# A change to a kernel

A Trainium2 kernel in raw Bass. Each change is traced through the code before it is run; then its result is given, and at the end why.

## The inputs

From the reference program:

~~~python
kernel_name = 'mk_hybrid_d1_jaxref_r4_8a3b77'
~~~

The reference program's inputs, by name, type and shape:

~~~text
L0_attn_a_x: float32 [8, 1024, 256]
L0_attn_a_Wq: float32 [256, 256]
L0_attn_a_Wk: float32 [256, 256]
L0_attn_a_Wv: float32 [256, 256]
L0_attn_a_Wo: float32 [256, 256]
L0_attn_b_maa_x: float32 [256]
L0_attn_b_maa_w: float32 [256]
L0_attn_b_maa_k: float32 [256]
L0_attn_b_maa_v: float32 [256]
L0_attn_b_maa_r: float32 [256]
L0_attn_b_maa_g: float32 [256]
L0_attn_b_maa_w1: float32 [256, 160]
L0_attn_b_maa_w2: float32 [5, 32, 256]
L0_attn_b_Wr: float32 [256, 256]
L0_attn_b_Wk: float32 [256, 256]
L0_attn_b_Wv: float32 [256, 256]
L0_attn_b_Wo: float32 [256, 256]
L0_attn_b_gate_w1: float32 [256, 64]
L0_attn_b_gate_w2: float32 [64, 256]
L0_attn_b_time_decay: float32 [256]
L0_attn_b_decay_w1: float32 [256, 64]
L0_attn_b_decay_w2: float32 [64, 256]
L0_attn_b_u: float32 [4, 64]
L0_attn_b_ln_g: float32 [256]
L0_attn_b_ln_b: float32 [256]
L0_ffn_w_gate: int32 [768, 256]
L0_ffn_w_up: int32 [768, 256]
L0_ffn_w_down: int32 [256, 768]
~~~

## The kernel

This version passes the check below. Parts that the changes do not touch are left out, as marked.

~~~python
import concourse.bass as bass
from concourse import mybir
from contextlib import ExitStack
NB, T, D = 8, 1024, 256
NT = T // 128
HALF = 512
NC = D // 128
NH, DH = 16, 16
HG = 4
NG = NH // HG
HID = 768
NM = HID // 128
DMIX, NMIX = 32, 5
DLOW = 64
WH = 64
# ... lines 16 to 20 left out
LEVELS = 7
# ... lines 22 to 45 left out
def psum_plan():
    p = []
    def add(kind, n, who):
# ... lines 49 to 100 left out
PLAN = psum_plan()
NTH = {(kind, i): n for n, (kind, i, _) in enumerate(PLAN)}
_seen = {"act": 0, "dve": 0}
RANK = []
# ... lines 105 to 107 left out
def build(nc, x_in, w_at, cs, b_vec, b_mat, ffn_w, consts, out, stop_after=None):
# ... lines 109 to 112 left out
    with ctx:
# ... lines 114 to 116 left out
        def sem(name):
            s = ctx.enter_context(nc.semaphore(name))
            sems.append(s)
            return s
# ... lines 121 to 123 left out
        xn = attn[:, :, :, :].rearrange("p i g t -> p i (g t)")[:, :, 0:D]
# ... lines 125 to 137 left out
        lng = sb("lng", [128, 2, D])
# ... lines 139 to 155 left out
        gmv = sb("gmv", [128, 2, 8, 2])
        grs = sb("grs", [128, 2, 8])
# ... lines 158 to 160 left out
        at = [0]
        def take(n, dt=f32, first=None):
            if first is not None:
                at[0] = first
            a = arena[:, at[0]:at[0] + n]
            at[0] += n
            assert at[0] <= ARENA, at[0]
            return a if dt == f32 else a.bitcast(dt)
# ... lines 169 to 183 left out
        at[0] = 0
# ... lines 185 to 189 left out
        wlow = part("wlow", [128, 1, 2 * NC * HID + NM * D])
        wgul = wlow[:, 0, 0:2 * NC * HID].rearrange("p (c n) -> p c n", c=NC)
        wdl = wlow[:, 0, 2 * NC * HID:].rearrange("p (m n) -> p m n", m=NM)
        tb = take(1024).rearrange("p (f t) -> p f t", f=2)
        ub = take(1024).rearrange("p (f t) -> p f t", f=2)
        hb = take(1024).rearrange("p (f t) -> p f t", f=2)
        def ct(a):
            return a.rearrange("p (c t) -> p c t", c=NC)
        xx_f = take(2048, f32, 0)
        xx, zT = ct(xx_f), ct(xx_f)
        xxx_f = take(2048)
        xxx, kn = ct(xxx_f), xxx_f.rearrange("p (c n i) -> p c n i", c=NC, n=NT)
        lora_f = take(2048)
        lora, S = ct(lora_f), lora_f[:, 0:1024].rearrange("p (c n j) -> p c n j", c=NC, n=NT)
        xf_f = take(4096)
        xf = xf_f.rearrange("p (b c t) -> p b c t", b=2, c=NC)
        A = xf_f.rearrange("p (c n h t) -> p c n h t", c=NC, n=NT, h=2)
        th = take(1024)
        wdec = ct(take(2048))
        kk = ct(take(2048))
        ku = ct(take(2048))
# ... lines 211 to 217 stand in the diff
        s_w = sem("weights_loaded")
        s_cast = sem("weights_cast")
        s_zero = sem("consts_zeroed")
        s_split = sem("weights_split")
        s_low = sem("weights_low_stored")
        s_flag = sem("flag_moved")
        filled = sem("psum_filled")
        act_emptied = sem("act_emptied")
        dve_emptied = sem("dve_emptied")
        x_loaded = [sem(f"x_loaded{i}") for i in (0, 1)]
        arena_set = sem("arena_set")
# ... lines 229 to 252 left out
        x_high = [sem("x_high1"), sem("x_high3")]
        h_high = [sem("h_high1"), sem("h_high3")]
        h_low = [sem("h_low1"), sem("h_low3")]
        wlow_loaded = [sem("wlow_loaded1"), sem("wlow_loaded3")]
        xx_done = sem("xx_done")
# ... lines 258 to 264 stand in the diff
        q_updated = sem("q_updated")
        k_updated = sem("k_updated")
        s_zeroed = sem("s_zeroed")
        s_chain = sem("s_chain")
        gn_stat = sem("gn_stat")
        gn_aggr = sem("gn_aggr")
        gn_eps = sem("gn_eps")
        gn_rstd = sem("gn_rstd")
        gn_lng = sem("gn_lng")
        gn_chain = sem("gn_chain")
        stored = sem("stored")
        emptied = {"act": act_emptied, "dve": dve_emptied}
        def bank(kind, i):
            return PB[NTH[kind, i] % RING]
        def wait_filled(eng, kind, i):
            eng.wait_ge(filled, NTH[kind, i] + 1)
        def wait_emptied(eng, kind, i):
            n = NTH[kind, i]
            eng.wait_ge(emptied[PLAN[n][2]], RANK[n])
        def wait_bank(eng, kind, i):
            n = NTH[kind, i] - RING
            if n >= 0:
                eng.wait_ge(emptied[PLAN[n][2]], RANK[n])
        NW = 2 * NC * HID + NM * D
        WF_AT = 22 * 1024
        with nc.Block() as block:
            @block.sync
            def _(sp):
                def load(dst, src):
                    sp.dma_start(dst, src).then_inc(s_w, 16)
                for k, w in enumerate(w_at[0:3]):
                    load(wqkv[:, :, D * k:D * k + D], w.rearrange("(c p) n -> p c n", p=128))
# ... lines 297 to 301 left out
                for k in range(4):
                    load(bm[:, :, D * k:D * k + D], b_mat[k].rearrange("(c p) n -> p c n", p=128))
# ... lines 304 to 312 left out
                for k in range(2):
                    load(lng[:, k, :], b_vec[1 + k].partition_broadcast(128))
# ... lines 315 to 338 left out
            def _(dve):
# ... lines 340 to 342 left out
                gate, up = (wf[:, NC * HID * r:NC * HID * (r + 1)].rearrange("p (c n) -> p c n", c=NC) for r in (0, 1))
# ... lines 344 to 350 left out
                dve.tensor_tensor(wgul[:, :, 0:HID], gate, wgu[:, :, 0:HID].bitcast(f32), ALU.subtract).then_inc(s_split, 1)
# ... lines 352 to 364 left out
        with nc.Fori(0, NB) as b:
            with nc.Block() as block:
                @block.sync
                def _(sp):
# ... lines 369 to 372 left out
                    for m in (0, 1):
                        heads = slice(8 * m, 8 * m + 8)
# ... lines 375 to 406 left out
                def _(pool):
# ... lines 408 to 411 left out
                    def ln_scale(k, f):
                        pool.wait_ge(ln_aggr[k], 4 * f + 4)
                        v = mv[:, 4 * f:4 * f + 4, 1:2].rearrange("p i a -> p (i a)")
                        pool.tensor_scalar(v, v, 1e-5, 1.0, ALU.add, ALU.mult).then_inc(ln_eps[k], 1)
# ... lines 416 to 440 left out
                    def ffn(s):
                        for e in range(2 * NM):
                            f, m = e // NM, e % NM
                            cols = slice(HALF * f, HALF * f + HALF)
# ... lines 445 to 447 left out
                    def over_sums(g):
                        for f in (0, 1):
# ... lines 450 to 452 left out
                            pool.tensor_tensor(a, a, sumT[:, f, :].rearrange("p (i t) -> p i t", i=4),
                                               ALU.mult).then_inc(attn_normed, 1)
# ... lines 455 to 460 left out
                        if g and u == NORM_AT:
                            over_sums(g - 1)
                    over_sums(NG - 1)
                    ln_scale(1, 0)
                    ln_scale(1, 1)
# ... lines 466 to 475 stand in the diff
                        a = xf[:, n // 4 % 2, c, HALF * f:HALF * f + HALF]
                        pool.tensor_tensor(a, a, xT[:, c, 1 + HALF * f:1 + HALF * f + HALF], ALU.add).then_inc(mix_added, 1)
                    wait_emptied(pool, "w", 3)
                    src, at_, n = wdec, 0, 512
                    for l in range(LEVELS):
# ... lines 481 to 484 left out
                        pool.tensor_tensor(dst, s2[:, :, :, 0], s2[:, :, :, 1], ALU.mult).then_inc(tot_done, 1)
                        src, at_, n = dst, at_ + n, n // 2
                    wait_filled(pool, "vb", 3)
                    pool.memset(A, 0.0).then_inc(a_zeroed, 1)
                    pool.memset(S[:, :, 0, :], 0.0).then_inc(s_zeroed, 1)
                    for l in range(LEVELS):
                        m = 1 << l
                        tm = wdec if l == 0 else tot[:, :, 1024 - 1024 // (m // 2) // 1:1024 - 1024 // m // 1 + 0]
                        for c in range(NC):
                            wait_filled(pool, "level", 4 * l + 2 * c + 1)
                            kv = kk[:, c, :].rearrange("p (n a m) -> p n a m", a=2, m=m)[:, :, 0, :]
                            w = tm[:, c, :].rearrange("p (n a) -> p n a", a=2)[:, :, 1:2].broadcast_to([128, 512 // m, m])
                            if l:
                                pool.wait_ge(k_updated, 2 * (l - 1) + c + 1)
                            pool.tensor_tensor(kv, kv, w, ALU.mult).then_inc(k_updated, 1)
                    for n in range(4):
                        pool.wait_ge(gn_aggr, 8 * n + 8)
                        v = gmv[:, n % 2, :, 1:2].rearrange("p i a -> p (i a)")
                        pool.tensor_scalar(v, v, 0.00064, 1.0, ALU.add, ALU.mult).then_inc(gn_eps, 1)
                        pool.wait_ge(gn_eps, n + 1)
                        pool.tensor_tensor(grs[:, n % 2, :], v, half_neg[:, :], ALU.pow).then_inc(gn_rstd, 1)
                        pool.wait_ge(gn_rstd, n + 1)
                        pool.wait_ge(gn_lng, n + 1)
                        z = xn[:, 2 * n:2 * n + 2, :]
                        zh = z.rearrange("p i (h j) -> p i h j", j=WH)
                        r = grs[:, n % 2, :].rearrange("p (i h a) -> p i h a", i=2, a=1).broadcast_to([128, 2, 4, WH])
                        pool.tensor_tensor(zh, zh, r, ALU.mult).then_inc(gn_chain, 1)
                        pool.wait_ge(gn_chain, 3 * n + 1)
                        pool.tensor_tensor(z, z, lng[:, 1:2, :].broadcast_to([128, 2, D]), ALU.add).then_inc(gn_chain, 1)
                        pool.wait_ge(gn_chain, 3 * n + 2)
                        pool.tensor_tensor(z, z, gt[:, 2 * n:2 * n + 2, :], ALU.mult).then_inc(gn_chain, 1)
                    ln_scale(3, 0)
                    ln_scale(3, 1)
                    ffn(1)
                @block.scalar
                def _(act):
                    def copy_xT(k, ns=range(4)):
                        for n in ns:
                            f, c = n // 2, n % 2
                            wait_filled(act, f"ln{k}", n)
                            act.activation(xT[:, c, 1 + HALF * f:1 + HALF * f + HALF], bank(f"ln{k}", n)[:, :],
                                           ACT.Copy).then_inc(act_emptied, 1)
                    copy_xT(0)
                    def mid(e):
                        act.wait_ge(rem_done, e + 1)
                        m, f, q = e // 4, e // 2 % 2, e % 2
                        act.activation(spl[:, m, q, 1, HALF * f:HALF * f + HALF].rearrange("p (a n) -> p a n", a=2),
                                       ta[e % 4], ACT.Copy).then_inc(mid_done, 1)
                    def high(e):
                        m, f, q = e // 4, e // 2 % 2, e % 2
                        act.wait_ge(roped, e + 1)
                        act.activation(spl[:, m, q, 0, HALF * f:HALF * f + HALF].rearrange("p (a n) -> p a n", a=2),
                                       ta[e % 4], ACT.Copy).then_inc(hi_done, 1)
                        if e % 4:
                            mid(e - 1)
                    def v_out(n):
                        wait_filled(act, "v", n)
                        act.activation(vp[:, 2 * n:2 * n + 2, :, 0:DH],
                                       bank("v", n)[:, :].rearrange("p (i h d) -> p i h d", i=2, h=NH),
                                       ACT.Copy).then_inc(act_emptied, 1)
# ... lines 545 to 553 left out
                    def pv_out(g):
                        act.wait_ge(pv_units, (g + 1) * len(UNITS))
                        for f in (0, 1):
                            act.activation(attn[:, 4 * f:4 * f + 4, g, :],
                                           PB[6 + f][:, :].rearrange("p (i t) -> p i t", i=4),
                                           ACT.Copy).then_inc(pv_copied, 1)
# ... lines 560 to 574 left out
                    def ffn(k, s):
                        def x_parts(ns):
                            for n in ns:
                                f, c = n // 2, n % 2
                                wait_filled(act, f"ln{k}", n)
                                act.activation(xh[:, c, HALF * f:HALF * f + HALF], bank(f"ln{k}", n)[:, :],
                                               ACT.Copy).then_inc(x_high[s], 1)
                        def h_part(e):
                            f, m = e // NM, e % NM
                            wait_emptied(act, f"gu{k}", 2 * e + 1)
                            act.activation(hh[:, m, HALF * f:HALF * f + HALF], hb[:, e % 2, :],
                                           ACT.Copy).then_inc(h_high[s], 1)
# ... lines 587 to 610 left out
                                           ACT.Tanh).then_inc(act_emptied, 1)
                    for n in range(4):
                        c, f = n % 2, n // 2
                        w = wdec[:, c, HALF * f:HALF * f + HALF]
                        wait_filled(act, "w", n)
# ... lines 616 to 627 stand in the diff
                        act.activation(gt[:, 2 * n:2 * n + 2, :], bank("g", n)[:, :].rearrange("p (i n) -> p i n", i=2),
                                       ACT.Copy).then_inc(act_emptied, 1)
                    for n in range(4):
                        c, f = n % 2, n // 2
                        wait_filled(act, "k", n)
                        act.activation(kk[:, c, HALF * f:HALF * f + HALF], bank("k", n)[:, :],
                                       ACT.Copy).then_inc(act_emptied, 1)
                    for n in range(4):
                        wait_filled(act, "vb", n)
                        act.activation(vt[:, 2 * n:2 * n + 2, :], bank("vb", n)[:, :].rearrange("p (i n) -> p i n", i=2),
                                       ACT.Copy).then_inc(act_emptied, 1)
                    for n in range(4):
                        wait_filled(act, "kt", n)
                        act.activation(kn[:, n // 2, 4 * (n % 2):4 * (n % 2) + 4, :],
                                       bank("kt", n)[:, :].rearrange("p (n i) -> p n i", n=4),
                                       ACT.Copy).then_inc(act_emptied, 1)
                    for n in range(4):
                        f, c = n // 2, n % 2
                        wait_filled(act, "zt", n)
                        act.activation(zT[:, c, HALF * f:HALF * f + HALF], bank("zt", n)[:, :],
                                       ACT.Copy).then_inc(act_emptied, 1)
                    ffn(3, 1)
                @block.vector
                def _(dve):
                    def ln_tile(k, i):
                        dve.bn_stats(stats[:, i, :], xres[:, i, :]).then_inc(ln_stat[k], 1)
                    def ln_half(k, f):
# ... lines 655 to 659 left out
                        for i in range(4 * f, 4 * f + 4):
                            dve.tensor_scalar(xn[:, i, :], xres[:, i, :], mv[:, i, 0:1], rstd[:, i:i + 1],
                                              ALU.subtract, ALU.mult).then_inc(ln_out[k], 1)
                    def residual(kind, n, s, scale=None):
                        wait_filled(dve, kind, n)
                        a = xres[:, 2 * n:2 * n + 2, :].rearrange("p i c -> p (i c)")
                        if scale is None:
                            dve.tensor_tensor(a, bank(kind, n)[:, :], a, ALU.add).then_inc(dve_emptied, 1)
                        else:
                            dve.scalar_tensor_tensor(out=a, in0=bank(kind, n)[:, :], scalar=scale, in1=a,
                                                     op0=ALU.mult, op1=ALU.add).then_inc(dve_emptied, 1)
                        dve.wait_ge(dve_emptied, RANK[NTH[kind, n]])
# ... lines 672 to 682 left out
                    def rotary(e):
# ... lines 684 to 693 left out
                        dve.tensor_tensor(main, ps, cos, ALU.mult).then_inc(dve_emptied, 1)
                        dve.wait_ge(rot_chain, 2 * e + 1)
                        dve.tensor_tensor(turned, turned, sin, ALU.mult).then_inc(rot_chain, 1)
                        wait_emptied(dve, "qk", e)
                        dve.wait_ge(rot_chain, 2 * e + 2)
                        dve.tensor_tensor(main, main, turned, ALU.add).then_inc(roped, 1)
                    for e in range(8):
                        rotary(e)
                    def max_piece(g, k):
                        h, (i, s0, n, col) = max_item_of(k)
                        wait_filled(dve, "max", g * NPC + k)
                        dve.reduce_max(mxp[:, g % 2, h, col:col + 1], bank("max", g * NPC + k)[:, 0:n],
                                       axis=AX.X).then_inc(dve_emptied, 1)
# ... lines 707 to 726 left out
                    def aug_out(g):
# ... lines 728 to 730 left out
                        dve.tensor_copy(augT[:, g % 2, :], bank("aug", g)[0:96, 0:64].bitcast(bf16)).then_inc(dve_emptied, 1)
                    for g in range(NG):
# ... lines 733 to 738 left out
                        dve.wait_ge(dve_emptied, RANK[NTH["max", g * NPC + NPC - 1]])
# ... lines 740 to 742 left out
                        dve.tensor_scalar(aug[:, 0, :, :], mg[:, :, 0:8], -1.0, None, ALU.mult).then_inc(aug_chain, 1)
                        dve.wait_ge(aug_chain, 6 * g + 2)
                        dve.scalar_tensor_tensor(out=af, in0=mg[:, :, 0:8], scalar=-1.0, in1=aug[:, 0, :, :],
                                                 op0=ALU.mult, op1=ALU.subtract).then_inc(aug_chain, 1)
# ... lines 747 to 756 left out
                    def x_low(k, s, ns):
                        for n in ns:
# ... lines 759 to 761 left out
                            dve.tensor_tensor(xl[:, c, cols], bank(f"ln{k}", n)[:, :], xh[:, c, cols].bitcast(f32),
                                              ALU.subtract).then_inc(dve_emptied, 1)
# ... lines 764 to 767 left out
                    def ffn(k, s):
                        def down(n):
                            residual(f"dn{k}", n, k, 0.5 * S8 * S8 * S8)
                        for e in range(2 * NM):
# ... lines 772 to 775 left out
                            dve.scalar_tensor_tensor(out=u, in0=tb[:, e % 2, :], scalar=1.0,
                                                     in1=bank(f"gu{k}", 2 * e)[:, :], op0=ALU.add,
                                                     op1=ALU.mult).then_inc(dve_emptied, 1)
                            wait_filled(dve, f"gu{k}", 2 * e + 1)
                            dve.wait_ge(dve_emptied, RANK[NTH[f"gu{k}", 2 * e]])
                            if e >= 2:
                                dve.wait_ge(h_low[s], e - 1)
                            dve.tensor_tensor(hb[:, e % 2, :], bank(f"gu{k}", 2 * e + 1)[:, :], u,
                                              ALU.mult).then_inc(dve_emptied, 1)
                            dve.wait_ge(dve_emptied, RANK[NTH[f"gu{k}", 2 * e + 1]])
# ... lines 786 to 791 left out
                    def differences(n):
                        f, c = n // 2, n % 2
                        cols = slice(HALF * f, HALF * f + HALF)
# ... lines 795 to 798 left out
                        dve.scalar_tensor_tensor(out=xxx[:, c, cols], in0=xx[:, c, cols], scalar=vec[:, 0, c:c + 1],
                                                 in1=now, op0=ALU.mult, op1=ALU.add).then_inc(xxx_done, 1)
                    def mixed(n):
                        mi, f, c = n // 4, n // 2 % 2, n % 2
                        cols = slice(HALF * f, HALF * f + HALF)
# ... lines 804 to 811 left out
                        dve.scalar_tensor_tensor(out=xf[:, mi % 2, c, cols], in0=bank("mix", n)[:, :],
                                                 scalar=vec[:, 1 + fi, c:c + 1], in1=xx[:, c, cols],
                                                 op0=ALU.add, op1=ALU.mult).then_inc(dve_emptied, 1)
# ... lines 815 to 820 left out
                    mixed(1)
                    for n in range(2, 4 * NMIX):
                        mixed(n)
                    for c in range(NC):
                        wait_emptied(dve, "k", 2 + c)
# ... lines 826 to 834 stand in the diff
                    for l in range(LEVELS):
# ... lines 836 to 856 stand in the diff
                            n = 2 * c + ch // 4
                            wait_filled(dve, "kv", n)
                            if ch:
                                dve.wait_ge(s_chain, 2 * (ch - 1) + c + 1)
                            kv = bank("kv", n)[:, WH * (ch % 4):WH * (ch % 4) + WH]
                            dve.scalar_tensor_tensor(out=S[:, c, ch + 1, :], in0=S[:, c, ch, :],
                                                     scalar=tot[:, c, 1008 + ch:1009 + ch], in1=kv,
                                                     op0=ALU.mult, op1=ALU.add).then_inc(s_chain, 1)
                            if ch in (3, NT - 2):
                                dve.wait_ge(s_chain, 2 * ch + c + 1)
                                dve.engine_nop().then_inc(dve_emptied, 1)
                    for n in range(4):
                        wait_filled(dve, "y", n)
                        if n >= 2:
                            dve.wait_ge(gn_chain, 3 * (n - 2) + 1)
                        ps = bank("y", n)[:, :].rearrange("p (a j) -> p a j", j=WH)
                        for a in range(8):
                            dve.bn_stats(gst[:, a, :], ps[:, a, :]).then_inc(gn_stat, 1)
                        dve.wait_ge(gn_stat, 8 * n + 8)
                        for a in range(8):
                            dve.bn_aggr(gmv[:, n % 2, a, :], gst[:, a, :]).then_inc(gn_aggr, 1)
                        dve.wait_ge(gn_aggr, 8 * n + 8)
                        z = xn[:, 2 * n:2 * n + 2, :]
                        dve.tensor_tensor(z.rearrange("p i (h j) -> p i h j", j=WH),
                                          bank("y", n)[:, :].rearrange("p (i h j) -> p i h j", i=2, j=WH),
                                          gmv[:, n % 2, :, 0:1].rearrange("p (i h) a -> p i h a", i=2).broadcast_to([128, 2, 4, WH]),
                                          ALU.subtract).then_inc(dve_emptied, 1)
                        dve.wait_ge(dve_emptied, RANK[NTH["y", n]])
                        dve.tensor_tensor(z, z, lng[:, 0:1, :].broadcast_to([128, 2, D]), ALU.mult).then_inc(gn_lng, 1)
                    for n in range(4):
                        if n == 3:
                            x_low(3, 1, (0, 1))
                        residual("ob", n, 2)
                    ffn(3, 1)
                @block.tensor
                def _(pe):
                    mm = pe.matmul
                    def transpose_x(k, ns=range(4)):
                        for n in ns:
                            f, c = n // 2, n % 2
                            wait_bank(pe, f"ln{k}", n)
                            for j in range(4):
                                i = 4 * f + j
                                pe.wait_ge(ln_out[k], i + 1)
                                last = pe.transpose(bank(f"ln{k}", n)[:, 128 * j:128 * j + 128],
                                                    xn[:, i, 128 * c:128 * c + 128], ident[:, :])
                            last.then_inc(filled, 1)
# ... lines 904 to 907 left out
                    def qk_item(e):
# ... lines 909 to 911 left out
                        w0 = D * q + 128 * m
                        for c in range(NC):
                            last = mm(bank("qk", e)[:, :], wqkv[:, c, w0:w0 + 128], xcols(c, f),
                                      start=(c == 0), stop=(c == NC - 1))
                        last.then_inc(filled, 1)
                    def v_item(n):
                        wait_bank(pe, "v", n)
                        for a in (0, 1):
                            for c in range(NC):
                                last = mm(bank("v", n)[:, D * a:D * a + D], xtile(c, 2 * n + a), wqkv[:, c, 2 * D:3 * D],
                                          start=(c == 0), stop=(c == NC - 1))
                        last.then_inc(filled, 1)
                    def max_item(g, k):
# ... lines 925 to 928 left out
                        diag = s0 + n == 128 * (i + 1)
# ... lines 930 to 933 left out
                        last.then_inc(filled, 1)
                    def score_item(g, k):
# ... lines 936 to 941 left out
                        mm(ps[:, 0:n], kst[0:AUG + 3, h, 128 * j:128 * j + 128], qst[0:AUG + 3, h, t0:t0 + n],
                           start=True, stop=True).then_inc(filled, 1)
# ... lines 944 to 965 left out
                    for t in range(NSC + DELAY):
# ... lines 967 to 970 left out
                        if NPC <= t < NSC + NPC and t % NPC == AUG_AT:
# ... lines 972 to 974 left out
                            pe.transpose(bank("aug", g)[0:96, 0:64].bitcast(bf16),
                                         aug[:, :, :, :].rearrange("p r h i -> p (r h i)"), identb[:, :]).then_inc(filled, 1)
# ... lines 977 to 996 left out
                    for n in range(4):
                        pe.wait_ge(attn_normed, 2 * NG - 1 + n // 2)
                        out_proj(n, 0, (NG - 1,))
                        out_proj(n, 1, range(NG)).then_inc(filled, 1)
                        if n == 2:
                            transpose_x(1, (0, 1))
                    def ffn(k, s, general):
# ... lines 1004 to 1007 left out
                        def down(n):
# ... lines 1009 to 1015 left out
                            last.then_inc(filled, 1)
                        if general:
                            pe.wait_ge(wlow_loaded[s], 16)
                        for f in (0, 1):
                            cols = slice(HALF * f, HALF * f + HALF)
                            wait_emptied(pe, f"ln{k}", 2 * f + 1)
                            for e in range(2 * NM):
# ... lines 1023 to 1027 left out
                                products(bank(f"gu{k}", 2 * NM * f + e)[:, :],
                                         [(w[:, c, rows], x[:, c, cols]) for c in range(NC)
                                          for w in ((wgu, wgul) if general else (wgu,)) for x in (xh, xl)]
                                         ).then_inc(filled, 1)
# ... lines 1032 to 1044 left out
                    def mix_item(mi, q):
# ... lines 1046 to 1049 left out
                        mm(bank("mix", n)[:, :], mw2[:, fi, 128 * co:128 * co + 128],
                           lora[:, fi // 4, HALF * f:HALF * f + HALF], start=True, stop=True).then_inc(filled, 1)
                    for n in range(4):
# ... lines 1053 to 1062 left out
                        last.then_inc(filled, 1)
                    def hidden(kind, r, w0, slot, n0):
                        for f in (0, 1):
# ... lines 1066 to 1070 left out
                            last.then_inc(filled, 1)
                    def channel_major(kind, w0, slot, n0):
                        for n in range(4):
# ... lines 1074 to 1076 left out
                            for c in range(NC):
                                last = mm(bank(kind, n)[:, :], bm[:, c, w0 + 128 * co:w0 + 128 * co + 128],
                                          xf[:, slot, c, HALF * f:HALF * f + HALF], start=(c == 0), stop=(c == NC - 1))
                            last.then_inc(filled, 1)
                    for mi in range(NMIX):
# ... lines 1082 to 1087 left out
                        if mi == 3:
                            for n in range(4):
# ... lines 1090 to 1092 left out
                                mm(bank("w", n)[:, :], low2[:, 1, 128 * co:128 * co + 128],
                                   th[:, HALF * f:HALF * f + HALF], start=True, stop=True).then_inc(filled, 1)
                            channel_major("r", 0, 0, 2)
                        if mi == 4:
                            for n in range(4):
                                wait_bank(pe, "g", n)
                                for a in (0, 1):
                                    last = mm(bank("g", n)[:, D * a:D * a + D], th[:, 128 * (2 * n + a):128 * (2 * n + a) + 128],
                                              low2[:, 0, :], start=True, stop=True)
                                last.then_inc(filled, 1)
                            channel_major("k", D, 1, 3)
                            for n in range(4):
                                pe.wait_ge(mix_added, 16 + 2 * (n // 2) + 2)
                                wait_bank(pe, "vb", n)
                                for a in (0, 1):
                                    i = 2 * n + a
                                    for c in range(NC):
                                        last = mm(bank("vb", n)[:, D * a:D * a + D], xf[:, 0, c, 128 * i:128 * i + 128],
# ... lines 1111 to 1141 stand in the diff
                        wait_bank(pe, "kt", n)
                        for a in range(4):
                            ch = 4 * (n % 2) + a
                            last = pe.transpose(bank("kt", n)[:, 128 * a:128 * a + 128], kk[:, c, 128 * ch:128 * ch + 128],
                                                ident[:, :])
                        last.then_inc(filled, 1)
                    for n in KV_ORDER:
# ... lines 1149 to 1151 left out
                        for a in range(4 if n % 2 == 0 else 3):
                            ch = 4 * (n % 2) + a
                            for h in (0, 1):
                                last = mm(bank("kv", n)[64 * h:64 * h + 64, WH * a:WH * a + WH],
                                          kn[:, c, ch, 64 * h:64 * h + 64], vt[:, ch, 128 * c + WH * h:128 * c + WH * h + WH],
# ... lines 1157 to 1163 stand in the diff
                        for a in (0, 1):
                            ch = 2 * n + a
                            for hd in range(4):
                                c, h = hd // 2, hd % 2
# ... lines 1168 to 1174 stand in the diff
                        for c in range(NC):
                            n = 2 * f + c
                            wait_bank(pe, "zt", n)
                            for j in range(4):
                                last = pe.transpose(bank("zt", n)[:, 128 * j:128 * j + 128],
                                                    xn[:, 4 * f + j, 128 * c:128 * c + 128], ident[:, :])
                            last.then_inc(filled, 1)
                        wait_emptied(pe, "zt", 2 * f + 1)
                        for n in (2 * f, 2 * f + 1):
                            wait_bank(pe, "ob", n)
                            for a in (0, 1):
                                i = 2 * n + a
                                for c in range(NC):
                                    last = mm(bank("ob", n)[:, D * a:D * a + D], zT[:, c, 128 * i:128 * i + 128],
                                              bm[:, c, 3 * D:4 * D], start=(c == 0), stop=(c == NC - 1))
                            last.then_inc(filled, 1)
# ... lines 1191 to 1238 left out
~~~

## The check

Each version is built for the chip and then run in the instruction-level simulator with its race detector on. The run must end, and the outputs must be finite and agree with the reference within bounds. A version can fail by a data race, a semaphore race, a deadlock, NaN or inf, wrong values, a read of memory that it has not written, or a refusal by the build. The simulator fills memory that was never written with NaN and refuses most reads of bytes that still belong to an earlier tile. The race detector takes semaphore waits and drains, with what follows from them, as order. Queue order serves between TensorE's matmuls and transposes, except in the row-tile case below; on another engine it does not order a compute instruction's write after an earlier compute instruction's read, whatever the distance. It also counts as data races, when nothing orders them, two engines on one PSUM bank and 32-partition quadrant, reads included; two matmuls from different row tiles of one tiling mode into one bank and quadrant; and two Pool instructions in which different Q7 cores both read or both write the same 16 partitions, the cores being counted from each operand's start partition. A wait on an engine's compute instruction covers its earlier compute instructions. Most reads of SBUF or PSUM bytes last written under another tensor's name are refused, padding included.

## Change 1, to the kernel above

~~~diff
--- before.py
+++ after.py
@@ -211,7 +211,7 @@
         tot = ct(take(2048))
         vt = take(2048).rearrange("p (i n) -> p i n", i=NT)
         gt = take(2048).rearrange("p (i n) -> p i n", i=NT)
-        qd = take(4096).rearrange("p (c h t) -> p c h t", c=NC, h=2)
+        qc = ct(take(2048))
         parts = nc.dram_tensor("parts", (2, 2, 3, DH, NH // 2, T), bf16).ap()
         wlow_dram = nc.dram_tensor("wlow_dram", (128, 2 * NC * HID + NM * D), f32).ap()
         PB = [ctx.enter_context(nc.psum_tensor(f"PB{i}", [128, 512], f32)) for i in range(8)]
@@ -258,7 +258,6 @@
         xxx_done = sem("xxx_done")
         mix_added = sem("mix_added")
         decay_exp = sem("decay_exp")
-        qd_zeroed = sem("qd_zeroed")
         a_zeroed = sem("a_zeroed")
         ku_done = sem("ku_done")
         tot_done = sem("tot_done")
@@ -466,10 +465,6 @@
                     ffn(0)
                     ln_scale(2, 0)
                     ln_scale(2, 1)
-                    pool.memset(qd[0:64, :, 1, :], 0.0).then_inc(qd_zeroed, 1)
-                    pool.wait_ge(qd_zeroed, 1)
-                    pool.memset(qd[64:128, :, 0, :], 0.0).then_inc(qd_zeroed, 1)
-                    pool.wait_ge(qd_zeroed, 2)
                     for n in range(4 * NMIX):
                         c, f = n % 2, n // 2 % 2
                         wait_emptied(pool, "mix", n)
@@ -616,12 +611,10 @@
                         act.activation(w, bank("w", n)[:, :], ACT.Exp, bias=vec[:, 6, c:c + 1]).then_inc(decay_exp, 1)
                         act.wait_ge(decay_exp, n + 1)
                         act.activation(w, w, ACT.Exp, scale=-1.0).then_inc(act_emptied, 1)
-                    act.wait_ge(qd_zeroed, 2)
                     for n in range(4):
                         c, f = n % 2, n // 2
                         wait_filled(act, "r", n)
-                        act.activation(qd[0:64, c, 0, HALF * f:HALF * f + HALF], bank("r", n)[0:64, :], ACT.Copy)
-                        act.activation(qd[64:128, c, 1, HALF * f:HALF * f + HALF], bank("r", n)[64:128, :],
+                        act.activation(qc[:, c, HALF * f:HALF * f + HALF], bank("r", n)[:, :],
                                        ACT.Copy).then_inc(act_emptied, 1)
                     for n in range(4):
                         wait_filled(act, "g", n)
@@ -826,9 +819,9 @@
                         dve.tensor_scalar(ku[:, c, :], kk[:, c, :], vec[:, 7, c:c + 1], None, ALU.mult).then_inc(ku_done, 1)
                     dve.wait_ge(a_zeroed, 1)
                     for n in range(8):
-                        c, q = n // 4, n % 4
+                        c, q, h = n // 4, n // 2 % 2, n % 2
                         wait_filled(dve, "diag", n)
-                        a = A[:, c, 2 * q:2 * q + 2, :, :].rearrange("p n h t -> p (n h) t")
+                        a = A[:, c, 4 * q:4 * q + 4, h, :]
                         dve.copy_predicated(a, dmask[:, :].rearrange("p (a t) -> p a t", a=1).broadcast_to([128, 4, 128]),
                                             bank("diag", n)[:, :].rearrange("p (a t) -> p a t", a=4)).then_inc(dve_emptied, 1)
                     dve.wait_ge(tot_done, LEVELS)
@@ -836,21 +829,19 @@
                         m = 1 << l
                         tm = wdec if l == 0 else tot[:, :, 1024 - 1024 // (m // 2):1024 - 1024 // m]
                         for c in range(NC):
-                            for q in (0, 1):
-                                n = 4 * l + 2 * c + q
-                                wait_filled(dve, "level", n)
-                                dve.wait_ge(dve_emptied, RANK[NTH["level", n - 4] if l else NTH["diag", 7]])
-                                a = A[:, c, 4 * q:4 * q + 4, :, :].rearrange("p n h (b s m) -> p (n h) b s m", s=2, m=m)[:, :, :, 1, :]
+                            n = 4 * l + 2 * c
+                            wait_filled(dve, "level", n + 1)
+                            qv = qc[:, c, :].rearrange("p (n s m) -> p n s m", s=2, m=m)[:, :, 1, :]
+                            w = tm[:, c, :].rearrange("p (n s) -> p n s", s=2)[:, :, 0:1].broadcast_to([128, 512 // m, m])
+                            if l:
+                                dve.wait_ge(q_updated, 2 * (l - 1) + c + 1)
+                            dve.tensor_tensor(qv, qv, w, ALU.mult).then_inc(q_updated, 1)
+                            for h in (0, 1):
+                                dve.wait_ge(dve_emptied, RANK[NTH["level", n + h - 4] if l else NTH["diag", 7]])
+                                a = A[:, c, :, h, :].rearrange("p n (b s m) -> p n b s m", s=2, m=m)[:, :, :, 1, :]
                                 mk = lmask[:, l:l + 1, :].broadcast_to([128, 8, 64]).rearrange("p a (b m) -> p a b m", m=m)
-                                dve.copy_predicated(a, mk, bank("level", n)[:, :].rearrange("p (a b m) -> p a b m", a=8, m=m)
+                                dve.copy_predicated(a, mk, bank("level", n + h)[:, :].rearrange("p (a b m) -> p a b m", a=8, m=m)
                                                     ).then_inc(dve_emptied, 1)
-                            for h in (0, 1):
-                                p = slice(64 * h, 64 * h + 64)
-                                qv = qd[p, c, h, :].rearrange("p (n s m) -> p n s m", s=2, m=m)[:, :, 1, :]
-                                w = tm[p, c, :].rearrange("p (n s) -> p n s", s=2)[:, :, 0:1].broadcast_to([64, 512 // m, m])
-                                if l:
-                                    dve.wait_ge(q_updated, 4 * (l - 1) + 2 * c + h + 1)
-                                dve.tensor_tensor(qv, qv, w, ALU.mult).then_inc(q_updated, 1)
                     dve.wait_ge(s_zeroed, 1)
                     for ch in range(NT - 1):
                         for c in range(NC):
@@ -1111,31 +1102,36 @@
                                                   bm[:, c, 2 * D:3 * D], start=(c == 0), stop=(c == NC - 1))
                                 last.then_inc(filled, 1)
                     wait_emptied(pe, "r", 3)
-                    for n in range(8):
-                        c, q = n // 4, n % 4
+                    for n in range(0, 8, 2):
+                        c, q = n // 4, n // 2 % 2
                         pe.wait_ge(ku_done, c + 1)
                         wait_bank(pe, "diag", n)
-                        for a in (0, 1):
-                            ch = 2 * q + a
-                            last = mm(bank("diag", n)[:, 256 * a:256 * a + 256].rearrange("p (h t) -> p h t", h=2),
-                                      ku[:, c, 128 * ch:128 * ch + 128], qd[:, c, :, 128 * ch:128 * ch + 128],
-                                      start=True, stop=True)
-                        last.then_inc(filled, 1)
+                        wait_bank(pe, "diag", n + 1)
+                        for a in range(4):
+                            ch = 4 * q + a
+                            for h in (0, 1):
+                                r = slice(64 * h, 64 * h + 64)
+                                last = mm(bank("diag", n + h)[:, 128 * a:128 * a + 128], ku[r, c, 128 * ch:128 * ch + 128],
+                                          qc[r, c, 128 * ch:128 * ch + 128], start=True, stop=True)
+                                if a == 3:
+                                    last.then_inc(filled, 1)
                     for l in range(LEVELS):
                         m = 1 << l
                         for c in range(NC):
-                            for q in (0, 1):
-                                n = 4 * l + 2 * c + q
-                                if l:
-                                    pe.wait_ge(q_updated, 4 * (l - 1) + 2 * c + 2)
-                                    pe.wait_ge(k_updated, 2 * (l - 1) + c + 1)
-                                wait_bank(pe, "level", n)
-                                for a in range(4):
-                                    ch = 4 * q + a
-                                    rhs = qd[:, c, :, 128 * ch:128 * ch + 128].rearrange("p h (b s m) -> p h b s m", s=2, m=m)[:, :, :, 1, :]
-                                    last = mm(bank("level", n)[:, 128 * a:128 * a + 128].rearrange("p (h b m) -> p h b m", h=2, m=m),
-                                              kk[:, c, 128 * ch:128 * ch + 128], rhs, start=True, stop=True)
-                                last.then_inc(filled, 1)
+                            n = 4 * l + 2 * c
+                            if l:
+                                pe.wait_ge(q_updated, 2 * (l - 1) + c + 1)
+                                pe.wait_ge(k_updated, 2 * (l - 1) + c + 1)
+                            wait_bank(pe, "level", n)
+                            wait_bank(pe, "level", n + 1)
+                            for ch in range(NT):
+                                for h in (0, 1):
+                                    r = slice(64 * h, 64 * h + 64)
+                                    rhs = qc[r, c, 128 * ch:128 * ch + 128].rearrange("p (b s m) -> p b s m", s=2, m=m)[:, :, 1, :]
+                                    last = mm(bank("level", n + h)[:, 64 * ch:64 * ch + 64].rearrange("p (b m) -> p b m", m=m),
+                                              kk[r, c, 128 * ch:128 * ch + 128], rhs, start=True, stop=True)
+                                    if ch == NT - 1:
+                                        last.then_inc(filled, 1)
                     for n in range(4):
                         c = n // 2
                         pe.wait_ge(k_updated, 2 * (LEVELS - 1) + c + 1)
@@ -1157,7 +1153,7 @@
                                           start=True, stop=True)
                         last.then_inc(filled, 1)
                     wait_emptied(pe, "level", LEVELS * 4 - 1)
-                    pe.wait_ge(q_updated, 4 * LEVELS)
+                    pe.wait_ge(q_updated, 2 * LEVELS)
                     for n in range(4):
                         wait_bank(pe, "y", n)
                         pe.wait_ge(s_chain, 2 * (2 * n + 1))
@@ -1168,7 +1164,8 @@
                                 o = bank("y", n)[:, D * a + WH * hd:D * a + WH * hd + WH]
                                 last = mm(o, A[:, c, ch, h, :], vt[:, ch, WH * hd:WH * hd + WH], start=True, stop=(ch == 0))
                                 if ch:
-                                    last = mm(o, qd[:, c, h, 128 * ch:128 * ch + 128], S[:, c, ch, :], start=False, stop=True)
+                                    r = slice(64 * h, 64 * h + 64)
+                                    last = mm(o, qc[r, c, 128 * ch:128 * ch + 128], S[r, c, ch, :], start=False, stop=True)
                         last.then_inc(filled, 1)
                     for f in (0, 1):
                         pe.wait_ge(gn_chain, 6 * f + 6)
~~~

### Trace

**Step 1. Hunks.**
- Allocation: `qd` (4096, c/h/t) becomes `qc = ct(take(2048))`, viewed [128, 2, 1024].
- Semaphore `qd_zeroed` goes.
- Pool: two memsets of `qd` and their two waits go.
- ACT: `wait_ge(qd_zeroed, 2)` goes, and two half-partition copies become one full copy into `qc`.
- DVE diag: bank n now holds one head h=n%2 over four chunks.
- DVE level: one q update per (l, c), before two copies; `q_updated` counts 2 per level.
- PE diag and level: K=64 matmuls on `r`, head h into bank n+h; both banks are awaited first.
- PE: final wait is `2 * LEVELS`.
- PE y: the state product uses `qc[r]`, `S[r]` (K=64).

**Step 2. Allocation and first write of `qc`.** `take(2048)` is smaller than before, so the assert on `ARENA` cannot newly fail. Nothing shown is taken after it. ACT loops n=0..3 with c=n%2, f=n//2: (0,0), (1,0), (0,1), (1,1), each 128 partitions by 512 columns. All 2048 columns are written, so the lost memset leaves no hole. `arena` is one tensor, so no name changes either.

**Step 3. Waits that went with the memsets.** Does ACT now overwrite bytes that an earlier phase still uses? The removed wait placed ACT behind Pool's `ffn(0)` and `ln_scale(2, *)`. ACT still does `wait_filled(act, "r", n)`. The r matmuls come at `mi == 3` and read `xf`, whose additions Pool posts as `mix_added`; the vb form of that wait is printed, the one for r is in left-out lines. The `mix` products before r need `lora` of this phase, so PE has passed its ffn, and Pool's additions stand behind its own ffn in program order. With the removed wait gone, `gt`, `kk` and `vt`, in the same arena, are also written by ACT behind nothing but a filled wait. The exact earlier tenants are in left-out lines; no printed access conflicts.

**Step 4. Diag shapes.** PE n=0: c=0, q=0, chunks 0..3, banks diag 0 (h=0) and 1 (h=1). n=2: q=1, chunks 4..7. n=6: c=1, q=1. DVE item 7: c=1, q=3%2=1, h=1, `A[:, 1, 4:8, 1, :]`, shape [128, 4, 128], against a bank seen as [128, 4, 128]. The matmul is [64,128] by [64,128] to [128,128], at column 128a. The old rhs had zeros in the other head's 64 rows, so dropping those rows gives the same sum. `A` is 4096 = 2·8·2·128. Item by item this matches.

**Step 5. Level shapes.** l=0, m=1: rhs [64, 64, 1] into 64 columns at 64·ch; eight chunks fill 512. l=3, m=8: b=8. l=6, m=64: b=1. The DVE destination `A[:, c, :, h, :]` with s=1 is [128, 8, 64/m, m], as are `mk` and the bank view. For the q update, `qv` is [128, 512/m, m]; for l=1 the tm slice is 0:512, hence 256 pairs, so w is [128, 256, 2]. At l=6 it is 1024-32 to 1024-16, 16 values, 8 pairs, and 512/64=8. Good.

**Step 6. Filled order and the read of `qc`.** PE's last four instructions of a level pair end with ch=7 h=0 (increment) then ch=7 h=1 (increment). The Trainium skill's TensorE page says matmuls start and complete in program order, tiles included. Item n rises before n+1, as PLAN counts them. DVE waits for item n+1 before it writes `qc[:, c, :]`, and that wait covers both heads' reads. At l=0 it also follows all diag reads. ACT's write of `qc` precedes, through `wait_emptied(pe, "r", 3)`.

**Step 7. `q_updated` values.** The update (l, c) is number 2l+c+1. DVE at l waits 2(l-1)+c+1, exactly (l-1, c). PE at l waits for the same count before reading. Final: 14 = 2·7, the total made. For l=0 no predecessor exists. The new single instruction covers both heads, so the count is neither short nor long.

**Step 8. Deadlock through the paired `wait_bank`?** Filling item N now needs item N+1-RING emptied. RING is in a left-out line. PV uses `PB[6 + f]`, which suggests six. With six, level 6 needs level 0 and level 1 emptied; DVE needs level 0 and 1 filled, and its q update needs only earlier counts. Level (l, c) needs `k_updated` of (l-1, c), for which Pool waits item 4(l-1)+2c+1. All arrows point to older items. No cycle is seen.

**Step 9. Writes of `A`.** Item n+h writes `A[:, c, :, h, :]`; the former write there is level n+h-4, which has equal c and h, and the code waits its RANK. At l=0 it waits diag 7. Closed by that line.

**Step 10. Row tiles in diag and level.** Rows 0-63 and 64-127 are different row tiles of one mode. Within a pair they go to banks n and n+1, never one bank. Can a bank see h=0 then h=1 in a later turn? With an even RING, parity keeps each bank on one head, and `wait_bank` orders refills anyhow behind a DVE reading of the former item.

**Step 11. Row tiles in y.** Here both heads share bank y n and all four quadrants. For n=0, ch=1: full K=128 `A` product for hd 0, then rows 0-63; full for hd 1, then rows 64-127; full for hd 2, then rows 0-63. Are the tiles at rows 0 and 64 a conflict? Between any two of them stands `mm(o, A[:, c, ch, h, :], ...)` over all 128 rows, into the same bank. The PSUM page's collision is for row tiles of one tiling mode; a full product is another mode and shares rows with both neighbours. Queue order serves from rows 0-63 to the full product and from it to rows 64-127, so order follows by way of it. A detector that compared the pair alone would still flag it; this is the weak point.

**Step 12. Accumulation in y.** The full product has start=True, the K=64 one start=False on the same 64 columns directly after. The next group's start clears bits of the whole bank, but the former group is finished. Values: `S[r]` holds head h's 64 key rows, which matches the kv output partitions 64h. Dropped rows were multiplied by zero.

**Step 13. Legality.** Bases 0 and 64 with K=64 are valid tile positions; both operands use the same `r`. DVE inputs `qc` and `tm` start at partition 0, so no quadrant mismatch. Each matmul stays in one bank.

**Step 14. Weighing.** No certain fault was found. The riskiest access is the pair of state products of heads 0 and 1 in one y bank, separated by the full-array `A` product. The forecast is a pass, with a bank race in y as the alternative.

Verdict before the run: it passes the check (chance of passing: 70 in 100).

### Result

The version failed with a data race.

~~~text
PsumBankConflict: PSUM bank conflict (core 0): PE WRITE(PB2) and the earlier PE WRITE(PB2) both use PSUM bank 2, partitions 0-31, and nothing orders them: the earlier instruction is PE instruction #1398 and engine PE is only synchronized with PE instructions through #1380. PSUM collision: two Tensor Engine matmuls from different row tiles (stationary operands at SBUF partitions 0 and 64, tiling mode 64x128) write the same PSUM bank quadrant (partitions 0-127 and 0-127) without ordering. The PE array runs different row tiles of one tiling mode concurrently; on trn2 this is NRT error 1004 (PSUM_COLLISION) at 4 or more fp32 columns per matmul and silently wrong sums at 1-2 columns.
Prior Instruction I-5269 :  PE Matmult out=[dt.float32@PB2_set+256:[[512, 128], [1, 64]]] in=[dt.float32@arena_set+4160:[[27648, 64], [1, 64]], dt.float32@arena_set+23680:[[27648, 64], [1, 128]]] start_tensor_calc=False stop_tensor_calc=True tile_size=(64, 128) tile_position=(0, 0) 
Current Instruction I-5271 :  PE Matmult out=[dt.float32@PB2_set+320:[[512, 128], [1, 64]]] in=[dt.float32@arena_set+1773632:[[27648, 64], [1, 64]], dt.float32@arena_set+1793152:[[27648, 64], [1, 128]]] start_tensor_calc=False stop_tensor_calc=True tile_size=(64, 128) tile_position=(64, 0) 
~~~

## Trying a fix

The message sets I-5269, rows from partition 0 into PB2+256, against I-5271, rows from partition 64 into PB2+320. Offset 256 is `D * a` with a=1, hd=0; 320 is hd=1. An a=0 pair would clash first, so this is y item 0, ch=1. Step 11 named the pair but cleared it through the full `A` product between them. Queue order does not hold across row tiles of one tiling mode in one bank and quadrant, and that product carries no completion wait: PE is synchronized only through #1380, while I-5269 is #1398. The line with `qc[r, ...]`, `S[r, ...]` made K=128 products into 64x128 tiles. One bank needs a completion wait between the heads. Running h=0 first needs one wait per bank and keeps the bank layout for DVE. Diag and level already separate heads by bank.

~~~diff
--- before.py
+++ after.py
@@ -259,4 +259,5 @@
         mix_added = sem("mix_added")
         decay_exp = sem("decay_exp")
+        y_rows = sem("y_rows")
         a_zeroed = sem("a_zeroed")
         ku_done = sem("ku_done")
@@ -1158,8 +1159,10 @@
                         wait_bank(pe, "y", n)
                         pe.wait_ge(s_chain, 2 * (2 * n + 1))
-                        for a in (0, 1):
-                            ch = 2 * n + a
-                            for hd in range(4):
-                                c, h = hd // 2, hd % 2
+                        for h in (0, 1):
+                            if h:
+                                last.then_inc(y_rows, 1)
+                                pe.wait_ge(y_rows, n + 1)
+                            for a, c in ((0, 0), (0, 1), (1, 0), (1, 1)):
+                                ch, hd = 2 * n + a, 2 * c + h
                                 o = bank("y", n)[:, D * a + WH * hd:D * a + WH * hd + WH]
                                 last = mm(o, A[:, c, ch, h, :], vt[:, ch, WH * hd:WH * hd + WH], start=True, stop=(ch == 0))
~~~

For each y bank the last h=0 state product posts `y_rows`; PE waits for n+1 before any h=1 product, and that wait covers all earlier h=0 tiles. Each `A` product still stands directly before its accumulation, so starts clear only finished groups. The count ends at 4. The new semaphore takes the place of `qd_zeroed`; its reset per iteration, through `sems`, is likely but left out. A fault in the phases after y, hidden until now, is the remaining risk. Chance of passing: 88 in 100.

The patched version passed the check.

The run confirms that one completion wait per `y` bank satisfies the check, and that no later fault was hidden; the patched version was not run on a chip. The patch cures the fault: every head 1 state product now follows all head 0 ones of its bank. It also holds head 1's `A` products, a little more order than the pair needs. The K=64 products stay.

## Why change 1 failed

The deciding rule is stated in the check, the message and the Trainium skill's PSUM page: two matmuls from different row tiles of one tiling mode must not write one bank and quadrant without order between them. A full-array product queued between them supplies none for the check.

In the passing kernel `qd` was zero-padded and multiplied over all 128 rows, so its state products in `y` were not split into row tiles.

On a chip, two such writes that overlap raise error 1004 at 4 or more fp32 columns per matmul, as here, and give silently wrong sums at 1-2 columns. Whether a full-array product between them keeps them apart is not measured on any page and not run.

The trace in hindsight. Step 11 found the exact place, then closed it wrongly: "Queue order serves from rows 0-63 to the full product and from it to rows 64-127, so order follows by way of it." Nobody had granted that chain. The check's text withholds queue order across row tiles of one tiling mode in one bank and quadrant and makes no exemption for a matmul of another mode between them. The printed loop had no wait inside the `hd` loop. That was enough before the run.

The step even named the outcome ("A detector that compared the pair alone would still flag it"), yet step 14, which called this the riskiest access, still forecast a pass.

Step 10 had used the right test within each pair of `diag` and `level` items, which keep heads in separate banks. Step 12 holds, and so does the 14 for `q_updated` in step 7; the patched version keeps both and passes.

To carry over. When a matmul is split into row tiles, list every PSUM bank and quadrant that different row tiles of one mode write, and look for a completion wait or an explicit drain, or order that follows from one, between those writes. A full-array matmul queued between them does not count as order for this check.
